# A change to a kernel

A Trainium2 kernel in raw Bass. Each change is traced through the code before it is run; then its result is given, and at the end why.

## The inputs

From the reference program:

~~~python
kernel_name = 'mk_seq_postln_d2_jaxref_r8_2f73bf'
~~~

The reference program's inputs, by name, type and shape:

~~~text
L0_attn_x: float32 [4, 1024, 128]
L0_attn_w_qkv: float32 [128, 384]
L0_attn_b_qkv: float32 [384]
L0_attn_w_proj: float32 [128, 128]
L0_attn_b_proj: float32 [128]
L0_ffn_Wr: float32 [128, 8]
L0_ffn_br: float32 [8]
L0_ffn_W1: float32 [8, 128, 512]
L0_ffn_b1: float32 [8, 512]
L0_ffn_W2: float32 [8, 512, 128]
L0_ffn_b2: float32 [8, 128]
L1_attn_Wq: float32 [128, 128]
L1_attn_bq: float32 [128]
L1_attn_Wk: float32 [128, 128]
L1_attn_bk: float32 [128]
L1_attn_Wv: float32 [128, 128]
L1_attn_bv: float32 [128]
L1_attn_Wo: float32 [128, 128]
L1_attn_bo: float32 [128]
L1_ffn_router_w: float32 [32, 128]
L1_ffn_router_bias: float32 [32]
L1_ffn_gate_w: float32 [32, 128, 128]
L1_ffn_up_w: float32 [32, 128, 128]
L1_ffn_down_w: float32 [32, 128, 128]
L1_ffn_sgate_w: float32 [512, 128]
L1_ffn_sup_w: float32 [512, 128]
L1_ffn_sdown_w: float32 [128, 512]
~~~

## The kernel

This version passes the check below. Parts that the changes do not touch are left out, as marked.

~~~python
import numpy as np
from collections import deque, namedtuple
from contextlib import ExitStack
import concourse.bass as bass
from concourse import mybir
fp32 = mybir.dt.float32
bf16 = mybir.dt.bfloat16
i32 = mybir.dt.int32
u32 = mybir.dt.uint32
ALU = mybir.AluOpType
ACT = mybir.ActivationFunctionType
AX = mybir.AxisListType
P = 128
BATCH, SEQ, C = 4, 1024, 128
N = BATCH * SEQ
TILES = N // P
TB = SEQ // P
HALF = 512
HEADS, HD = 16, 8
# ... lines 20 to 30 left out
GH = 4
STEPS = BATCH * HEADS // GH
# ... lines 33 to 42 left out
class Order:
    def __init__(self, engine, sem, base=0):
        self.engine, self.sem, self.base, self.count = engine, sem, base, 0
    def done(self, instruction):
        self.count += 1
        instruction.then_inc(self.sem, 1)
        self.engine.wait_ge(self.sem, self.base + self.count)
class Later:
    def __init__(self, engine, sem, count=0):
        self.engine, self.sem, self.count = engine, sem, count
    def mark(self, instruction):
        self.count += 1
        instruction.then_inc(self.sem, 1)
    def ready(self):
        self.engine.wait_ge(self.sem, self.count)
# ... lines 58 to 63 left out
def wait_past(engine, sem, count):
    if not isinstance(count, int) or count > 0:
        engine.wait_ge(sem, count)
AHEAD, AHEAD1 = 2, 2
class Spaced:
    def __init__(self, pool, landed):
        self.pool, self.landed, self.count = pool, landed, 0
    def start(self, **transfer):
        lap, u = divmod(self.count, len(self.landed))
# ... lines 73 to 75 left out
        self.count += 1
def wait_landed(engine, landed, count):
    ahead = len(landed)
    for u in range(ahead):
        if count > u:
            engine.wait_ge(landed[u], (count + ahead - 1 - u) // ahead * 16)
# ... lines 82 to 92 left out
def stage_setup(nc, G, I):
    with ExitStack() as ctx:
        M = Mem(nc, ctx)
        filled, shaped = M.sem("filled"), M.sem("shaped")
        G.spent = M.sems
        with nc.Block() as block:
            @block.gpsimd
            def _(pool):
                pool.memset(G.ident[:], 0.0).then_inc(filled, 1)
# ... lines 102 to 117 left out
                pool.affine_select(out=G.ident[:], in_=G.ident[:], compare_op=ALU.not_equal, fill=1.0,
                                   base=0, pattern=[[-1, P]], channel_multiplier=1).then_inc(shaped, 1)
                pool.affine_select(out=G.before_b[:], in_=G.before_b[:], compare_op=ALU.is_gt, fill=0.0,
                                   base=0, pattern=[[1, P]], channel_multiplier=-1).then_inc(shaped, 1)
                pool.wait_ge(shaped, 2)
def emit_clear(engine, dst, value, cleared):
    rows, width = dst.shape
    each = rows // P
    return engine.dma_start(dst.rearrange("(p s) c -> p s c", s=each),
                            value[:, None, :].to_broadcast([P, each, width])).then_inc(cleared, 16)
# ... lines 128 to 149 left out
def stage_linear_attention(nc, G, I, R):
    NORMED = 0
    KV = 2 * C
    OUT = C + HEADS
    PER_BANK = HALF // OUT
    with ExitStack() as ctx:
# ... lines 156 to 185 left out
        B = G.bank
# ... lines 187 to 195 left out
        with nc.Block() as block:
            @block.sync
            def _(sp):
# ... lines 199 to 207 left out
                for b in range(BATCH):
                    sp.dma_start(G.x_rows[:, b * TB:(b + 1) * TB, :],
# ... lines 210 to 213 left out
                def keep(i):
                    sp.wait_ge(norm_done, i + 1)
                    sp.dma_start(G.x_rows[:, tiles(i), :], x_new[:]).then_inc(x_kept, 16)
# ... lines 217 to 226 left out
            def _(pe):
# ... lines 228 to 253 left out
                def turn(rows, psum_done):
                    for t in range(TB):
                        mm = pe.transpose(B[TURNED[t // 4]][:, (t % 4) * P:(t % 4 + 1) * P], rows[:, t, :], G.ident[:])
# ... lines 257 to 265 left out
                def back(i, before, more):
                    pe.wait_ge(heads_done, i * 2 + 2)
                    pe.wait_ge(qT_done, i * 2 + 2)
                    for t in range(TB):
                        at = (t % PER_BANK) * OUT
                        mm = pe.matmul(B[t // PER_BANK][:, at:at + OUT], qT[:, t * P:(t + 1) * P], kv_heads[:],
                                       start=(at == 0), stop=True, skip_group_check=True)
# ... lines 273 to 305 left out
            def _(act):
# ... lines 307 to 343 left out
            def _(pool):
# ... lines 345 to 347 left out
                for i in range(BATCH):
                    pool.tensor_tensor(G.x_rows[:, tiles(i), :], G.x_rows[:, tiles(i), :],
                                       bproj[:, None, :].to_broadcast([P, TB, C]), ALU.add).then_inc(xb_done, 1)
                @repeat(pool, BATCH)
                def _(i):
# ... lines 353 to 357 left out
            def _(dve):
# ... lines 359 to 394 left out
                def early_choice():
# ... lines 396 to 398 left out
                    R.vec_count = order.count
                def back(i, before, more):
# ... lines 401 to 418 left out
                    for c in range(2):
                        dve.wait_ge(y_done, i * 2 + c + 1)
                        dve.tensor_tensor(y[:, 4 * c:4 * c + 4, :], B[1 + c][:].rearrange("p (t n) -> p t n", t=4),
                                          G.x_rows[:, bass.ds(i * TB + 4 * c, 4), :], ALU.add).then_inc(y_taken, 1)
# ... lines 423 to 439 left out
                    assert order.count == STEPS_A
# ... lines 441 to 448 left out
        self.E, self.K, self.G = experts, chosen, G
# ... lines 450 to 525 left out
def stage_route0(nc, G, I, R, W, S):
    BITS = 30
    with ExitStack() as ctx:
# ... lines 529 to 534 left out
        count, tried, spread = M.sb("count", [P, 3], bf16), M.sb("tried", [P, 3]), M.sb("spread", [P, E0])
# ... lines 536 to 555 left out
        B = G.bank
        over = lambda v: v[:, None, :].to_broadcast([P, TILES, E0])
        with nc.Block() as block:
            @block.sync
            def _(sp):
# ... lines 561 to 570 left out
            def _(pool):
# ... lines 572 to 585 left out
            def _(act):
# ... lines 587 to 591 left out
            def _(pe):
# ... lines 593 to 595 left out
                for c in range(2):
                    mm = pe.transpose(B[0][:, c * P:(c + 1) * P], flat[:, c * P:(c + 1) * P], G.ident[:])
                mm.then_inc(gateT_psum, 1)
                for i in range(BITS // 2):
                    pe.wait_ge(cnt_in, i + 1)
                    pe.matmul(B[1][:, 0:3], same_expert[:], count[:], start=True, stop=True).then_inc(cnt_out, 1)
# ... lines 602 to 619 left out
            def _(dve):
# ... lines 621 to 635 left out
                for i in range(BITS // 2):
                    for j in range(3):
                        last = dve.tensor_scalar(compared[:, j], gateT[:], tried[:, j:j + 1], None, ALU.is_ge, ALU.add,
                                                 accum_out=count[:, j:j + 1])
# ... lines 640 to 702 left out
def stage_experts0(nc, G, I, S, W):
    HC = H0 // P
    ST = SLOTS0 // P
    FIRST = min(SLOTS0, HALF)
    PARTS = ((0, FIRST), (FIRST, SLOTS0))
    RING = 3
    with ExitStack() as ctx:
# ... lines 710 to 712 left out
        rows = [M.sb(f"rows_{v}", [P, ST, C]) for v in ring]
# ... lines 714 to 719 left out
        B = G.bank
        with nc.Block() as block:
            @block.gpsimd
            def _(pool):
                spaced = Spaced(pool, landed)
                for e in range(E0):
                    if e >= RING:
                        pool.wait_ge(xT_psum, e - RING + 1)
                    for s in range(ST):
                        spaced.start(out=rows[e % RING][:, s, :], out_offset=None, in_=G.x_dram,
# ... lines 730 to 732 left out
            def _(sp):
# ... lines 734 to 748 left out
            def _(pe):
                def turn(e):
# ... lines 751 to 753 left out
                    for s in range(ST):
                        c, at = divmod(s * P, HALF)
                        mm = pe.transpose(B[c][:, at:at + P], rows[e % RING][:, s, :], G.ident[:])
                    mm.then_inc(xT_psum, 1)
                turn(0)
                for e in range(E0):
# ... lines 760 to 776 left out
                    for s in range(ST):
                        n, at = divmod(s * C, HALF)
                        for c in range(HC):
                            if s == 0:
                                pe.wait_ge(h_done, e * HC + c + 1)
                            mm = pe.matmul(B[6 + n][:, at:at + C], hT[:, c, s * P:(s + 1) * P], w2[u][:, c, :],
                                           start=(c == 0 and at == 0), stop=(c == HC - 1), skip_group_check=True)
                    mm.then_inc(y_psum, 1)
            @block.scalar
            def _(act):
# ... lines 787 to 806 left out
            def _(dve):
# ... lines 808 to 818 left out
LOAD_PARTS = 4
def emit_combine_load(sp, b, got, here, expert_out, choices):
    rows, part = SEQ * choices, SEQ * choices // LOAD_PARTS
    for q in range(LOAD_PARTS):
        t = slice(q * TB // LOAD_PARTS, (q + 1) * TB // LOAD_PARTS)
        sp.dma_start(got[:, t].rearrange("p t k c -> p t (k c)"),
                     expert_out[bass.ds(b * rows + q * part, part), :]
# ... lines 826 to 828 left out
def max_units():
    units = []
    for qt in range(TB):
        for seg in range(qt // 4 + 1):
            width = min(HALF, (qt + 1) * P - seg * HALF)
            heads = max(1, min(GH, HALF // width))
            if qt == 0:
                heads = 2
            units += [(qt, seg, h, heads, width) for h in range(0, GH, heads)]
    return units + ["maxima"]
EXP_UNITS = [(c, j) for c in range(2) for j in range(4 * c + 4)]
MAX_UNITS = max_units()
SLOTS = len(EXP_UNITS)
# ... lines 842 to 871 left out
        for side, operand in enumerate((G.qa[b], G.ka[b])):
# ... lines 873 to 876 left out
EARLIEST_FREE = (STEPS - 3) % BUFS
# ... lines 878 to 880 left out
def emit_load_direct(sp, G, Q, which, part):
    heads = Q.parts[which][0:GH * HD, part, :]
    rows = (G.qa, G.ka)[which][0]
    for copy in range(3):
        first = (copy * 3 * HD + part) if which == 0 else (part * 3 * HD + copy)
        sp.dma_start(rows[first:first + 3 * HD - 2:3], heads).then_inc(G.here[0], 16)
# ... lines 887 to 903 left out
def step_plan():
    def flags(n):
        return n == 0, n + 1 < STEPS, n + 2 < STEPS
    count = lambda n: sum(map(len, schedule(*flags(n))))
    base = [len(MAX_UNITS) + EARLY]
    for n in range(STEPS):
        base.append(base[-1] + count(n))
    return flags, base
def run_steps(engine, body):
    flags, base = step_plan()
    for n in range(STEPS):
        body(Step(n, n % BUFS, n // BUFS), base[n], base[n] % 2, flags(n))
    return base[STEPS]
QUARTERS = 4
BATCH_SLOTS = QUARTERS * SLOTS
Finish = namedtuple("Finish", "turn_att proj moments scale each turn_new logits softmax exp choose count place pick scatter paced")
LATER = Finish(turn_att=(12, 13), proj=(15, 16), moments=(18, 24), scale=26, each=2, turn_new=(28, 30), logits=32,
               softmax=(34, 35), exp=36, choose=(38, 45), count=45, place=(47, 49), pick=(50, 60), scatter=52, paced=4 * TB)
AT_ONCE = Finish(turn_att=(4, 5), proj=(7, 8), moments=(10, 12), scale=14, each=4, turn_new=(15, 16), logits=18,
                 softmax=(20, 20), exp=21, choose=(22, 27), count=27, place=(29, 30), pick=(31, 42), scatter=32, paced=12)
FINISH = {0: LATER, 1: LATER, 2: AT_ONCE}
QKV_UNITS = [("turn_x", 0), ("turn_x", 1), ("q", 0), ("k", 0), ("q", 1), ("k", 1), ("v", 0), ("v", 1)]
FINISH_UNITS = [("turn_att", 0), ("turn_att", 1), ("proj", 0), ("proj", 1), ("turn_new", 0), ("turn_new", 1),
                ("logits", 0), ("count", 0)]
QKV_AT, SCALE_AT, PARTS_AT, REST_AT = 4, 1, (11, 12, 14, 15), (12, 13, 15, 16)
GU_FROM = 3 * QUARTERS - 1
BIAS_AT, GATHER_AT, COMBINE_AT, MOMENTS_AT, NORM_AT = 3, 5, 22, (26, 31), 32
def side_units():
    at = {}
    for b in range(BATCH):
        if b + 1 < BATCH:
            for n, (kind, c) in enumerate(QKV_UNITS):
                at[b * BATCH_SLOTS + QKV_AT + n] = kind, b + 1, c
        if b:
            f, base = FINISH[b - 1], b * BATCH_SLOTS
            for kind, slots in (("turn_att", f.turn_att), ("proj", f.proj), ("turn_new", f.turn_new),
                                ("logits", (f.logits,)), ("count", (f.count,))):
                for c, r in enumerate(slots):
                    assert base + r not in at
                    at[base + r] = kind, b - 1, c
    return at
SIDE_AT = side_units()
SIDE_ORDER = ([(kind, 0, c) for kind, c in QKV_UNITS] + [SIDE_AT[g] for g in sorted(SIDE_AT)]
              + [(kind, BATCH - 1, c) for kind, c in FINISH_UNITS])
SIDE_NO = {unit: n for n, unit in enumerate(SIDE_ORDER)}
def out_numbers():
    flags, base = step_plan()
    numbers = {}
    for n in range(1, STEPS):
        work = [what for slot in schedule(*flags(n)) for what in slot]
        numbers[n - 1] = base[n] + work.index(("out", -1, 0))
    return numbers
OUT_NO = out_numbers()
FIRST_UNITS, FIRST_BANKS = 6, 4
def in_second_bank(unit):
    kind, b, c = unit
    return b == BATCH - 1 and c == 1 and kind in ("turn_att", "proj", "turn_new")
SECOND_MOMENTS_AT = 26
class Chain:
    def __init__(self, M, G):
        self.G, self.bank = G, G.bank[7]
        self.w_q, self.w_k, self.w_v, self.w_o = [M.sb(f"w{x}_sb", [P, C]) for x in "qkvo"]
        self.b_q, self.b_k = M.sb("bq1_sb", [P, 1]), M.sb("bk1_sb", [P, 1])
        self.b_v, self.b_o = M.sb("bv1_sb", [P, C]), M.sb("bo_sb", [P, C])
        self.w_r, self.b_r = M.sb("wr1_sb", [P, E1]), M.sb("br1_sb", [P, E1])
        self.xT = M.sb("side_xT", [P, SEQ])
        self.stats, self.mv = M.sb("side_stats", [P, TB, 6]), M.sb("side_mv", [P, TB, 2])
        self.var_eps, self.less_mean, self.rstd, self.shift = [
            [M.sb(f"{name}_{x}", [P, TB]) for x in "qr"] for name in ("var_eps", "less_mean", "rstd", "shift")]
        self.att = [M.sb(f"att{u}", [P, TB, HEADS // GH, GH * HD]) for u in range(2)]
        self.attT = M.sb("attT_sb", [P, SEQ])
        self.logits, self.prob = M.sb("logits1", [P, TB, E1]), M.sb("prob1", [P, TB, E1])
        self.total = M.sb("total1", [P, TB])
        self.top, self.top_at = M.sb("top1", [P, TB, 8]), M.sb("top_at1", [P, TB, 8], u32)
        self.onehot = M.sb("onehot1", [P, K1, TB, E1], bf16)
        self.member, self.mask = M.sb("member1", [P, TB, E1], bf16), M.sb("mask1", [P, TB, E1], bf16)
        self.by_expert, self.scanned = M.sb("by_expert1", [P, E1, TB]), M.sb("scanned1", [P, E1, TB])
        self.goes_on = M.sb("goes_on1", [P, E1, TB])
        self.position, self.picked = M.sb("position1", [P, TB, E1]), M.sb("picked1", [P, TB, E1])
        self.start0, self.start, self.start_b = M.sb("start0", [P, E1]), M.sb("start1", [P, E1]), M.sb("start_b", [P, E1])
        self.tiles, self.delta = M.sb("part_tiles", [P, 2, E1 + 1]), M.sb("delta", [P, 2, E1])
        self.end_row = M.sb("end_row", [1, 2, E1], i32)
        self.is_expert = self.onehot[:].rearrange("p k t e -> p (k t) e")
        self.moved = self.attT[:].rearrange("p (j e) -> p j e", e=E1)
        self.move = M.sb("move", [P, TB * K1])
        self.tiles_i, self.tiles_f = M.sb("tiles_i", [P, E1], i32), M.sb("tiles_f", [P, E1])
        self.ends, self.skipped, self.compared = M.sb("ends", [P, E1]), M.sb("skipped", [P, E1]), M.sb("cmp", [P, E1])
        self.table = M.sb("table", [P, 2, 2])
        self.table_done, self.dense_done = M.sem("table_done"), M.sem("dense_done")
        self.ends_done, self.ends_cleared, self.tiles_blank = M.sem("ends_done"), M.sem("ends_cleared"), M.sem("tiles_blank")
        self.weights = M.sem("side_weights")
        self.side, self.side_read = M.sem("side"), M.sem("side_read")
        self.steps, self.start_set = M.sem("side_steps"), M.sem("start_set")
        self.var_done, self.norm_done, self.scaled = [
            [M.sem(f"{name}_{x}") for x in "qr"] for name in ("var_done", "norm_done", "scaled")]
        self.rstd_done = [M.sem(f"rstd_done_{x}") for x in "qr"]
        self.biased = M.sem("biased")
        self.exp_in, self.exp_out, self.to_count = M.sem("exp_in1"), M.sem("exp_out1"), M.sem("to_count1")
        self.rows_ready = M.sem("rows_ready")
        self.scattered = [M.sem(f"scattered{u}") for u in range(2)]
        self.xT_kept = M.sem("xT_kept")
    def x(self, b):
        return self.G.x_rows[:, tiles(b), :]
    def bank_of(self, unit):
        kind, b, c = unit
        n = SIDE_NO[unit]
        if n < FIRST_UNITS:
            return self.G.bank[n % FIRST_BANKS]
        return self.G.bank[6] if in_second_bank(unit) else self.bank
    def read_past(self, engine, unit):
        engine.wait_ge(self.side_read, SIDE_NO[unit] + 1)
    def written(self, engine, unit):
        engine.wait_ge(self.side, SIDE_NO[unit] + 1)
def emit_chain_weights(sp, S, I):
    for dst, name in ((S.w_q, "Wq"), (S.w_k, "Wk"), (S.w_v, "Wv"), (S.b_q, "bq"), (S.b_k, "bk"),
                      (S.w_o, "Wo"), (S.w_r, "Wr1")):
        sp.dma_start(dst[:], I[name]).then_inc(S.weights, 16)
    for dst, name in ((S.b_v, "bv"), (S.b_o, "bo"), (S.b_r, "br1")):
# ... lines 1022 to 1027 stand in the diff
    no = SIDE_NO[unit]
    if in_second_bank(unit):
        pe.wait_ge(S.side_read, no - 1)
    elif no >= FIRST_UNITS:
        pe.wait_ge(S.side_read, no)
    elif no >= FIRST_BANKS:
        pe.wait_ge(S.side_read, no - FIRST_BANKS + 1)
    half = range(4 * c, 4 * c + 4)
    if kind == "turn_x":
        pe.wait_ge(S.scaled[0], b * TB + 4 * c + 4)
        for t in half:
            mm = pe.transpose(bank[:, (t % 4) * P:(t % 4 + 1) * P], G.x_rows[:, b * TB + t, :], G.ident[:])
    elif kind in ("q", "k"):
        S.read_past(pe, ("turn_x", b, c))
        mm = pe.matmul(bank, (S.w_q if kind == "q" else S.w_k)[:], S.xT[:, c * HALF:(c + 1) * HALF], start=True, stop=True)
    elif kind == "v":
        for t in half:
            mm = pe.matmul(bank[:, (t % 4) * P:(t % 4 + 1) * P], S.xT[:, t * P:(t + 1) * P], S.w_v[:],
                           start=(t % 4 == 0), stop=True, skip_group_check=True)
    elif kind == "turn_att":
        if b + 1 < BATCH:
            pe.wait_ge(Q.small_read, OUT_NO[(b + 1) * QUARTERS - 1] + 1)
        for t in half:
            mm = pe.transpose(bank[:, (t % 4) * P:(t % 4 + 1) * P], S.att[b % 2][:, t].rearrange("p g e -> p (g e)"), G.ident[:])
    elif kind == "proj":
        S.read_past(pe, ("turn_att", b, 1) if b == BATCH - 1 else ("turn_att", b, c))
        for t in half:
            mm = pe.matmul(bank[:, (t % 4) * C:(t % 4 + 1) * C], S.attT[:, t * P:(t + 1) * P], S.w_o[:],
                           start=(t % 4 == 0), stop=True, skip_group_check=True)
    elif kind == "turn_new":
        pe.wait_ge(S.scaled[1], (b + 1) * TB if b == BATCH - 1 else b * TB + 4 * c + 4)
        for t in half:
            mm = pe.transpose(bank[:, (t % 4) * P:(t % 4 + 1) * P], G.x_rows[:, b * TB + t, :], G.ident[:])
    elif kind == "logits":
        S.read_past(pe, ("turn_new", b, 1))
        for t in range(TB):
            mm = pe.matmul(bank[:, t * E1:(t + 1) * E1], S.xT[:, t * P:(t + 1) * P], S.w_r[:],
                           start=(t == 0), stop=True, skip_group_check=True)
    else:
        pe.wait_ge(S.to_count, b + 1)
        flat = S.mask[:].rearrange("p t e -> p (t e)")
        pe.matmul(bank[:, 0:TB * E1], G.before_b[:], flat, start=True, stop=True, skip_group_check=True)
        mm = pe.matmul(bank[:, TB * E1:2 * TB * E1], G.ones_b[:], flat, start=False, stop=True, skip_group_check=True)
    mm.then_inc(S.side, 1)
def emit_side_scalar(act, S, Q, unit):
    kind, b, c = unit
    half = slice(c * HALF, (c + 1) * HALF)
    S.written(act, unit)
    if kind == "turn_x":
        if b > 2:
            act.wait_ge(S.xT_kept, (b - 2) * 16)
        act.activation(S.xT[:, half], S.bank_of(unit), ACT.Copy).then_inc(S.side_read, 1)
    elif kind == "turn_new":
        if b:
            act.wait_ge(S.xT_kept, b * 16)
        act.activation(S.xT[:, half], S.bank_of(unit), ACT.Copy).then_inc(S.side_read, 1)
    elif kind == "turn_att":
        if b == BATCH - 1:
            act.wait_ge(S.dense_done, 2)
        act.activation(S.attT[:, half], S.bank_of(unit), ACT.Copy).then_inc(S.side_read, 1)
    elif kind == "q":
        if b:
            act.wait_ge(Q.part_done[0], b * 3)
        act.activation(Q.full[0][:, half], S.bank_of(unit), ACT.Identity, bias=Q.b_q_scaled[:], scale=SCORE_SCALE).then_inc(S.side_read, 1)
    elif kind == "k":
        if b:
            act.wait_ge(Q.part_done[1], b * 3)
        act.activation(Q.full[1][:, half], S.bank_of(unit), ACT.Identity, bias=S.b_k[:]).then_inc(S.side_read, 1)
def emit_scale(act, S, x, b, y, first, count):
    act.wait_ge(S.norm_done[x], b + 1)
    for t in range(first, first + count):
        act.activation(S.G.x_rows[:, b * TB + t, :], y(t), ACT.Identity, bias=S.shift[x][:, t:t + 1],
                       scale=S.rstd[x][:, t:t + 1]).then_inc(S.scaled[x], 1)
def emit_part(act, S, Q, s, b, j):
    if j == 0:
        S.read_past(act, ("qk"[s], b, 1))
        if b:
            act.wait_ge(Q.parts_kept, b * 96)
    else:
        act.wait_ge(Q.rest_done[s], b + 1)
# ... lines 1108 to 1128 left out
    G = S.G
# ... lines 1130 to 1147 left out
    G, got = S.G, Q.got
# ... lines 1149 to 1152 left out
    before = (b - 1) * 4
# ... lines 1154 to 1158 left out
    G = S.G
# ... lines 1160 to 1167 left out
def load_ends(nc, S, part, first, last, which):
    _, at = nc.values_load_multi_w_load_instructions(
        S.end_row[0:1, part, first:last], engines=(which,), min_val=0, max_val=E1 * REGION - P,
        skip_runtime_bounds_check_because="a region holds one row for each token and two tiles more")
    return at
# ... lines 1173 to 1202 left out
def emit_side_vector(dve, S, Q, unit):
    kind, b, c = unit
    bank = S.bank_of(unit)
    S.written(dve, unit)
    if kind == "v":
        rows = Q.v_rows[b % 2]
        if b >= 2:
            dve.wait_ge(Q.widened, (b - 1) * QUARTERS)
        for t in range(4):
            last = dve.tensor_tensor(rows[:, :, 4 * c + t, :, 0:HD],
                                     bank[:, t * P:(t + 1) * P].rearrange("p (g h e) -> p g h e", g=HEADS // GH, h=GH),
                                     S.b_v[:].rearrange("p (g h e) -> p g h e", g=HEADS // GH, h=GH), ALU.add)
        last.then_inc(S.side_read, 1)
    elif kind == "proj":
        dve.wait_ge(S.biased, b + 1)
        x = S.G.x_rows[:, b * TB + 4 * c:b * TB + 4 * c + 4, :]
        dve.tensor_tensor(x, bank.rearrange("p (t n) -> p t n", t=4), x, ALU.add).then_inc(S.side_read, 1)
    elif kind == "logits":
        dve.tensor_tensor(S.logits[:], bank[:, 0:TB * E1].rearrange("p (t e) -> p t e", e=E1),
                          S.b_r[:, None, :].to_broadcast([P, TB, E1]), ALU.add).then_inc(S.side_read, 1)
# ... lines 1223 to 1272 left out
def place(dve, S, order, b):
    flat = lambda x: x[:].rearrange("p e t -> p (e t)")
    S.written(dve, ("count", b, 0))
    order.mark(dve.tensor_copy(S.by_expert[:], S.bank[:, TB * E1:2 * TB * E1].rearrange("p (t e) -> p e t", e=E1)))
# ... lines 1277 to 1288 left out
    dve.tensor_tensor(S.position[:], S.bank[:, 0:TB * E1].rearrange("p (t e) -> p t e", e=E1),
                      S.by_expert[:].rearrange("p e t -> p t e"), ALU.add).then_inc(S.side_read, 1)
    yield
    S.read_past(dve, ("count", b, 0))
def pick(dve, S, order, b):
    G = S.G
# ... lines 1295 to 1381 left out
    G, wide = S.G, [P, TB * K1, E1]
# ... lines 1383 to 1400 left out
class Queue:
# ... lines 1402 to 1405 left out
    def advance(self, count):
        for _ in range(count):
# ... lines 1408 to 1415 left out
class Qkv:
    def __init__(self, M, room):
        taken = 0
        def take(width):
            nonlocal taken
            taken += width
            return room[:, taken - width:taken]
        self.got = take(TB * K0 * C).rearrange("p (t k c) -> p t k c", t=TB, k=K0)
        self.full = [take(SEQ) for _ in range(2)]
        self.parts = [take(3 * SEQ // 2).bitcast(bf16).rearrange("p (j n) -> p j n", j=3) for _ in range(2)]
# ... lines 1426 to 1433 left out
def stage_attention(nc, G, I, S):
    with ExitStack() as ctx:
# ... lines 1436 to 1449 left out
        PS, B = G.psum, G.bank
        Q.small_read = small_read
        SMALL, OUT = (4, 5), 6
        _, base_of = step_plan()
# ... lines 1454 to 1458 left out
        with nc.Block() as block:
            @block.sync
            def _(sp):
                def keep_parts(b):
                    for j in range(3):
                        for s, store in enumerate((G.q_steps, G.k_steps)):
                            sp.wait_ge(Q.part_done[s], b * 3 + j + 1)
                            sp.dma_start(store[b * QUARTERS:(b + 1) * QUARTERS, j], Q.parts[s][:, j, :]).then_inc(Q.parts_kept, 16)
# ... lines 1467 to 1476 left out
                def body(s, base, odd, flags):
                    first, more, more2 = flags
                    b, quarter = divmod(s.n, QUARTERS)
                    if more2:
                        if not first:
                            sp.wait_ge(pv, s.n * SLOTS)
                        sp.wait_ge(Q.parts_kept, ((s.n + 2) // QUARTERS + 1) * 96)
# ... lines 1484 to 1487 left out
                    if s.n == QUARTERS:
# ... lines 1489 to 1496 left out
                    if s.n == STEPS - 3:
                        sp.wait_ge(S.ends_done, 1)
                        emit_clear_ends(nc, sp, G, S, 0)
                    if s.n == STEPS - 2:
                        sp.wait_ge(pv, (STEPS - 2) * SLOTS)
# ... lines 1502 to 1504 left out
                    if b and quarter == QUARTERS - 1:
# ... lines 1506 to 1509 left out
            def _(pool):
# ... lines 1511 to 1527 left out
                def widen(n):
                    S.read_past(pool, ("v", n // QUARTERS, 1))
                    if n >= BUFS:
                        pool.wait_ge(pv, (n - BUFS + 1) * SLOTS)
                    pool.tensor_copy(v_wide[n % BUFS][:, :, :, PAD:PAD + HD + 1],
                                     Q.v_rows[n // QUARTERS % 2][:, n % QUARTERS]).then_inc(Q.widened, 1)
# ... lines 1534 to 1545 left out
                for g in range(STEPS * SLOTS):
                    b, r = divmod(g, BATCH_SLOTS)
                    if r % SLOTS == 0 and g // SLOTS + 1 < STEPS:
                        widen(g // SLOTS + 1)
# ... lines 1550 to 1560 left out
                    if b + 2 < BATCH and r == COMBINE_AT:
                        pool.wait_ge(split, b * QUARTERS + r // SLOTS + 2)
                        emit_combine0(pool, S, Q, b + 2)
                    if b + 2 < BATCH and r == NORM_AT:
                        emit_norm(pool, S, 0, b + 2)
                    if b:
                        finish(b - 1, r, g)
                    if b >= 2:
                        finish(b - 2, r + BATCH_SLOTS, g)
                    if b + 1 == BATCH and r == BIAS_AT + SLOTS:
                        emit_bias(pool, S, b)
            @block.tensor
            def _(pe):
                pe.wait_ge(S.weights, 11 * 16)
                for kind, c in QKV_UNITS:
                    emit_side_tensor(pe, S, Q, (kind, 0, c))
                pe.wait_ge(G.mask_rows_here, 2 * BUFS * 16)
                pe.wait_ge(G.ones_here, BUFS * 16)
                pe.wait_ge(rows_done, 1)
                def emit_small(number, odd, s, what):
                    kind, ahead, u = what
                    bank = B[SMALL[odd]]
                    if number >= 2:
                        pe.wait_ge(small_read, number - 1)
                    if kind == "out":
                        pe.wait_ge(out_read, s.n + ahead + 1)
                        for t in range(4):
                            mm = pe.transpose(bank[:, t * P:(t + 1) * P], outT[(s.n + ahead) % 2][:, t * P:(t + 1) * P], G.ident[:])
                    elif u == "maxima":
                        pe.wait_ge(small_read, number)
                        pe.wait_ge(neg_done, s.n + ahead + 1)
                        mm = pe.transpose(bank[0:TB * GH, 0:P], neg_max[:], G.ident[:])
                    else:
                        b = (s.buf + ahead) % BUFS
                        qt, seg, h0, heads, width = u
                        if u == MAX_UNITS[0]:
                            t = s.next(ahead) if ahead else s
                            pe.wait_ge(here[b], loads_until(t))
                        diagonal = seg * HALF + width == (qt + 1) * P
                        plain = width - P if diagonal else width
                        for h in range(heads):
                            if plain:
                                mm = pe.matmul(bank[:, h * width:h * width + plain], qa[b][0:ROWS_MAX, h0 + h, qt * P:(qt + 1) * P],
                                               ka[b][0:ROWS_MAX, h0 + h, seg * HALF:seg * HALF + plain],
                                               start=(h == 0), stop=True, skip_group_check=True)
                            if diagonal:
                                mm = pe.matmul(bank[:, h * width + plain:(h + 1) * width],
                                               qa[b][0:ROWS_DIAGONAL, h0 + h, qt * P:(qt + 1) * P],
                                               ka[b][0:ROWS_DIAGONAL, h0 + h, qt * P:(qt + 1) * P],
                                               start=(h == 0 and plain == 0), stop=True, skip_group_check=True)
                    mm.then_inc(small, 1)
                def emit_scores(s, k, pair):
                    c, j = EXP_UNITS[k]
                    q0 = max(c * HALF, j * P)
                    if k or s.n:
                        pe.wait_ge(exps, s.n * (2 * SLOTS) + 2 * k + pair - 1)
                    for h in (2 * pair, 2 * pair + 1):
                        out = B[h][:, 0:(c + 1) * HALF - q0]
                        plain = q0 + P if q0 == j * P else q0
                        if plain < (c + 1) * HALF:
                            mm = pe.matmul(out[:, plain - q0:], ka[s.buf][0:ROWS_ALL, h, j * P:(j + 1) * P],
                                           qa[s.buf][0:ROWS_ALL, h, plain:(c + 1) * HALF], start=True, stop=True,
                                           skip_group_check=True)
                        if plain > q0:
                            mm = pe.matmul(out[:, 0:P], ka[s.buf][0:ROWS_DIAGONAL, h, j * P:(j + 1) * P],
                                           qa[s.buf][0:ROWS_DIAGONAL, h, q0:plain], start=(plain == (c + 1) * HALF), stop=True,
                                           skip_group_check=True)
                    mm.then_inc(scores, 1)
                def emit_pv(s, k):
                    c, j = EXP_UNITS[k]
                    q0 = max(c * HALF, j * P)
                    pe.wait_ge(exps, s.n * (2 * SLOTS) + 2 * k + 2)
                    if k == 0:
                        pe.wait_ge(Q.widened, s.n + 1)
                        if s.n:
                            pe.wait_ge(out_read, s.n)
                    for h in range(GH):
                        mm = pe.matmul(B[OUT][32 * h:32 * (h + 1), q0 - c * HALF:HALF],
                                       v_wide[s.buf][:, j, h, PAD * (1 - c):PAD * (1 - c) + 32],
                                       probs[k % PRING][:, h, 0:(c + 1) * HALF - q0],
                                       start=(k == 0), stop=(k == SLOTS - 1), skip_group_check=True)
                    mm.then_inc(pv, 1)
                number = 0
                for s, units in ((Step(0, 0, 0), MAX_UNITS), (Step(1, 1, 0), MAX_UNITS[:EARLY])):
# ... lines 1645 to 1650 stand in the diff
                    for k, slot in enumerate(schedule(*flags)):
                        behind = []
                        if slot and slot[-1][2] == "maxima":
                            slot, behind = slot[:-1], slot[-1:]
                        apart = [slot[:len(slot) // 3], slot[len(slot) // 3:2 * len(slot) // 3], slot[2 * len(slot) // 3:]]
                        for part, pair in zip(apart, (0, 1, None)):
                            for what in part:
                                emit_small(base + n, (odd + n) % 2, s, what)
# ... lines 1659 to 1670 stand in the diff
                            emit_side_tensor(pe, S, Q, SIDE_AT[s.n * SLOTS + k])
                base = run_steps(pe, body)
                last = Step(STEPS - 1, (STEPS - 1) % BUFS, 0)
                emit_pv(last, SLOTS - 1)
                emit_small(base, base % 2, last, ("out", 0, 0))
            @block.scalar
            def _(act):
                act.wait_ge(S.weights, 11 * 16)
                act.wait_ge(Q.bias_scaled, 1)
                emit_scale(act, S, 0, 0, Q.y, 0, TB)
                for kind, c in QKV_UNITS:
                    if kind != "v":
                        emit_side_scalar(act, S, Q, (kind, 0, c))
                for j in range(2):
                    for s in range(2):
                        emit_part(act, S, Q, s, 0, j)
                    act.wait_ge(Q.part_done[1], j + 1)
                    emit_load_direct(act, G, Q, 1, j)
                act.wait_ge(Q.part_done[1], 3)
                emit_load_direct(act, G, Q, 1, 2)
                def emit_out(n):
                    act.wait_ge(pv, (n + 1) * SLOTS)
                    if n >= 2:
                        act.wait_ge(small, base_of[n])
                    act.activation(outT[n % 2][:], B[OUT], ACT.Copy).then_inc(out_read, 1)
                def beside(g):
                    b, r = divmod(g, BATCH_SLOTS)
                    if g - 1 in SIDE_AT and SIDE_AT[g - 1][0] in ("turn_x", "q", "k", "turn_att", "turn_new"):
                        emit_side_scalar(act, S, Q, SIDE_AT[g - 1])
                    if b + 1 < BATCH and SCALE_AT <= r < SCALE_AT + 4:
                        emit_scale(act, S, 0, b + 1, Q.y, 2 * (r - SCALE_AT), 2)
                    if b + 1 < BATCH and r in PARTS_AT:
                        n = PARTS_AT.index(r)
                        emit_part(act, S, Q, n % 2, b + 1, n // 2)
                    if b:
                        f = FINISH[b - 1]
                        if f.scale <= r < f.scale + TB // f.each:
                            emit_scale(act, S, 1, b - 1, lambda t: G.x_rows[:, (b - 1) * TB + t, :], f.each * (r - f.scale), f.each)
                        if r == f.exp:
                            emit_exp1(act, S, b - 1)
                def body(s, base, odd, flags):
                    for k in range(SLOTS):
                        c, j = EXP_UNITS[k]
                        q0 = max(c * HALF, j * P)
                        w = (c + 1) * HALF - q0
                        if k >= PRING or not flags[0]:
                            act.wait_ge(pv, s.n * SLOTS + k - PRING + 1)
                        for pair in range(2):
                            act.wait_ge(scores, s.n * (2 * SLOTS) + 2 * k + pair + 1)
                            act.activation(probs[k % PRING][:, 2 * pair:2 * pair + 2, 0:w],
                                           PS[:, 2 * pair:2 * pair + 2, 0:w], ACT.Exp).then_inc(exps, 1)
                            if pair == 0:
                                beside(s.n * SLOTS + k)
                        if k == 0 and not flags[0]:
                            emit_out(s.n - 1)
                run_steps(act, body)
                emit_out(STEPS - 1)
            @block.vector
            def _(dve):
                order = Later(dve, S.steps)
                queue = Queue()
                dve.memset(B[OUT], 0.0).then_inc(rows_done, 1)
                dve.wait_ge(S.weights, 11 * 16)
                dve.tensor_scalar(Q.b_q_scaled[:], S.b_q[:], SCORE_SCALE, None, ALU.mult).then_inc(Q.bias_scaled, 1)
                for u in range(2):
                    dve.memset(Q.v_rows[u][:], 1.0).then_inc(Q.ones_set, 1)
                for b in range(BUFS):
                    dve.memset(v_wide[b][:], 0.0).then_inc(blanked, 1)
                for q in range(TB // 2):
                    combine_pair(dve, S, Q, order, 0, q)
                queue.add(aggregate(dve, S, order, 0, 0))
                queue.drain()
                dve.wait_ge(Q.ones_set, 2)
                for s in range(2):
                    emit_rest(dve, S, Q, s, 0)
                for s in range(2):
                    emit_last_part(dve, S, Q, s, 0)
                for c in range(2):
                    emit_side_vector(dve, S, Q, ("v", 0, c))
                dve.wait_ge(preset, 1)
# ... lines 1751 to 1753 left out
                def emit_small(number, odd, s, what, order):
                    kind, ahead, u = what
                    bank = B[SMALL[odd]]
                    dve.wait_ge(small, number + 1)
                    if kind == "out":
                        v = bank.rearrange("p (t h c e) -> p t h c e", t=4, h=GH, c=2)
                        n = s.n + ahead
                        b, g = divmod(n, QUARTERS)
# ... lines 1762 to 1770 left out
                    elif u == "maxima":
                        order.done(dve.tensor_copy(max_parts[:, 0, :], bank[0:TB * GH, 0:P]))
                        dve.tensor_tensor(max_rest[:], bank[0:TB * GH, 0:P], max_parts[:, 0, :], ALU.subtract).then_inc(small_read, 1)
# ... lines 1774 to 1776 left out
                    else:
                        qt, seg, h0, heads, width = u
                        dve.tensor_reduce(maxima[:, seg, h0:h0 + heads, qt],
                                          bank[:, 0:heads * width].rearrange("p (h k) -> p h k", h=heads),
# ... lines 1781 to 1801 left out
                def begin(b, r):
                    f = FINISH[b]
                    if r == f.moments[0]:
                        queue.add(measure(dve, S, order, 1, b, lambda t: G.x_rows[:, b * TB + t, :]))
# ... lines 1806 to 1822 left out
                def body(s, base, odd, flags):
                    n = 0
                    for k, slot in enumerate(schedule(*flags)):
                        g = s.n * SLOTS + k
# ... lines 1827 to 1835 left out
                        read = g - 1 in SIDE_AT and SIDE_AT[g - 1][0] in ("v", "proj", "logits")
                        for m, what in enumerate(slot):
                            emit_small(base + n, (odd + n) % 2, s, what, small_order)
                            n += 1
                            if read and m == min(1, len(slot) - 1):
                                emit_side_vector(dve, S, Q, SIDE_AT[g - 1])
# ... lines 1842 to 1845 left out
                        if read:
                            emit_side_vector(dve, S, Q, SIDE_AT[g - 1])
# ... lines 1848 to 1852 left out
                emit_small(base, base % 2, Step(STEPS - 1, 0, 0), ("out", 0, 0), small_order)
                dve.wait_ge(small_read, base + 1)
                S.steps_so_far = order.count
# ... lines 1856 to 1858 left out
HALF_TILES = TB // 2
class Ffn:
    def __init__(self, M, G, S):
        self.G, self.S = G, S
# ... lines 1863 to 1871 left out
FT, RING = 4, 4
# ... lines 1873 to 1888 left out
def stage_experts1(nc, G, I, S, F, out):
    with ExitStack() as ctx:
# ... lines 1891 to 1894 left out
        rows = [M.sb(f"g_rows{v}", [P, FT, C]) for v in range(RING)]
# ... lines 1896 to 1902 left out
        pair_landed = [[M.sem(f"pair_landed{v}_{q}") for q in range(2)] for v in range(GOT_RING)]
# ... lines 1904 to 1911 left out
        B = G.bank
        XT_BANK, HT_BANK, Y_BANK, OUT_BANK = B[0], B[3], B[4], B[5]
        GU = G.psum[:, 1:3, :].rearrange("p b (s x h) -> p (b s) x h", s=2, x=2)
        x_last = lambda t: G.x_rows[:, LAST * TB + t, :]
# ... lines 1916 to 1928 left out
        with nc.Block() as block:
            @block.sync
            def _(sp):
                def load(n):
# ... lines 1933 to 1936 left out
                    _, at = nc.values_load_multi_w_load_instructions(
# ... lines 1938 to 1940 left out
                    for t in range(FT):
                        sp.dma_start(rows[v][:, t, :], G.sorted1[bass.ds(at[t] * P, P), :]).then_inc(here[v], 16)
# ... lines 1943 to 1972 left out
                for first, last in ((0, HALF_TILES - 1), (HALF_TILES - 1, HALF_TILES)):
                    at = TILES - HALF_TILES
                    sp.wait_ge(norm_done, at + last)
                    sp.dma_start(out[LAST, HALF + first * P:HALF + last * P, :].rearrange("(t p) c -> p t c", p=P),
                                 acc[:, at + first:at + last, :]).then_inc(stored, 16)
                sp.wait_ge(stored, (HALVES + 1) * 16)
            @block.tensor
            def _(pe):
                experts = {}
                def load_experts(n):
                    part, g = divmod(n, PART_GROUPS)
                    pe.wait_ge(table_read, part + 1)
                    _, values = nc.values_load_multi_w_load_instructions(
                        tile_tab[0:1, part, g * FT:(g + 2) * FT], engines=(mybir.EngineType.PE,),
                        min_val=0, max_val=E1 - 1, skip_runtime_bounds_check_because=
                        "the tables count experts up from 0 and take the minimum with E1 - 1")
                    experts[n], experts[n + 1] = values[:FT], values[FT:]
                def emit_table(part):
                    pe.wait_ge(S.table_done, part + 1)
                    for c in range(2):
                        mm = pe.matmul(OUT_BANK[0:1, c * P:(c + 1) * P], S.table[:, part, c:c + 1], G.ident[:],
                                       start=(c == 0), stop=True, skip_group_check=True)
                    mm.then_inc(table_psum, 1)
                def emit_xT(n):
# ... lines 1997 to 1999 left out
                    for s in range(FT):
                        mm = pe.transpose(XT_BANK[:, s * P:(s + 1) * P], rows[v][:, s, :], G.ident[:])
                    mm.then_inc(xT_psum, 1)
                def emit_group(n):
                    pe.wait_ge(xT_done, n + 1)
                    wait_past(pe, h_done, n)
                    for s in range(FT):
                        at = (s % 2) * 2 * H1
                        mm = pe.matmul(B[1 + s // 2][:, at:at + 2 * H1], xT[n % 2][:, s * P:(s + 1) * P],
# ... lines 2009 to 2011 left out
                def emit_hT(n):
                    pe.wait_ge(h_done, n + 1)
                    wait_past(pe, hT_done, n)
                    for s in range(FT):
                        mm = pe.transpose(HT_BANK[:, s * P:(s + 1) * P], h[n % 2][:, s * H1:(s + 1) * H1], G.ident[:])
# ... lines 2017 to 2024 left out
                def emit_chunk(i, c):
                    m = chunk_unit(i, c)
                    pe.wait_ge(h_done, max(m - 1, GROUPS))
                    for bank, w in zip(gate_up(m), (F.w_g, F.w_u)):
                        mm = pe.matmul(bank, w[:, c * P:(c + 1) * P], F.xT(i), start=True, stop=True)
# ... lines 2030 to 2047 left out
                for n in range(GROUPS):
# ... lines 2049 to 2051 left out
                    if n == COUNT_AT:
                        emit_chain("count", 0)
# ... lines 2054 to 2084 left out
            def _(act):
# ... lines 2086 to 2151 left out
            def _(dve):
# ... lines 2153 to 2173 left out
                def emit_sums(i, q):
# ... lines 2175 to 2178 left out
                    for k in range(K1):
                        for t in (2 * q, 2 * q + 1):
                            at = i * HALF_TILES + t
                            last = dve.scalar_tensor_tensor(out=acc[:, at, :], in0=got[i % GOT_RING][:, t, k, :],
                                                            scalar=G.gate1[:, at, k:k + 1],
                                                            in1=acc[:, at, :] if k else G.x_rows[:, at, :], op0=ALU.mult, op1=ALU.add)
# ... lines 2185 to 2202 left out
                def emit_tile(i, t):
                    at = i * HALF_TILES + t
                    dve.wait_ge(tile_landed[t], K1 * 16)
                    for k in range(K1):
                        order.done(dve.scalar_tensor_tensor(out=acc[:, at, :], in0=got[i % GOT_RING][:, t, k, :],
                                                            scalar=G.gate1[:, at, k:k + 1],
                                                            in1=acc[:, at, :] if k else G.x_rows[:, at, :], op0=ALU.mult, op1=ALU.add))
                        if k == 0:
                            order.done(dve.tensor_tensor(acc[:, at, :], OUT_BANK[:, t * C:(t + 1) * C], acc[:, at, :], ALU.add))
                    order.done(dve.bn_stats(stats[:, t, :], acc[:, at, :]))
# ... lines 2213 to 2275 left out
            def _(pool):
                spaced, gathers = Spaced(pool, landed), Spaced(pool, got_landed)
                def gather(i, t, k):
                    at = i * HALF_TILES + t
                    transfer = dict(out=got[i % GOT_RING][:, t, k, :], out_offset=None, in_=G.expert_out1[i // BATCH],
                                    in_offset=bass.IndirectOffsetOnAxis(ap=G.dense1[:, at, k:k + 1], axis=0),
# ... lines 2282 to 2287 left out
                def emit_rstd(i, first, last):
                    part, no = slice(first, last), i + (first > 0)
                    pool.wait_ge(var_done, i + 1 if i < HALVES - 1 else i + last)
                    pool.tensor_tensor(rstd[:, i, part], var_eps[:, i, part], G.minus_half[:, part], ALU.pow).then_inc(rstd_done, 1)
                    pool.wait_ge(rstd_done, no + 1)
# ... lines 2293 to 2322 left out
def build(nc, I, out):
    G = Shared()
    with ExitStack() as ctx:
        M = Mem(nc, ctx)
        G.psum = ctx.enter_context(nc.psum_tensor("psum", [P, 8, HALF], fp32))
        G.bank = [G.psum[:, b, :] for b in range(8)]
        G.x_rows = M.sb("x_rows", [P, TILES, C])
        G.blank = M.sb("blank", [P, C])
        G.ident, G.ones = M.sb("ident", [P, P]), M.sb("ones_sb", [P, P])
        G.ones_b, G.before_b = M.sb("ones_b", [P, P], bf16), M.sb("before_b", [P, P], bf16)
        G.lane_b, G.tile_after_b = M.sb("lane_b", [P, P], bf16), M.sb("tile_after_b", [P, TILES], bf16)
        G.var_ready, G.rstd_ready = M.sem("var_ready"), M.sem("rstd_ready")
        G.steps, G.product_done = M.sem("steps"), M.sem("product_done")
        G.cleared = M.sem("cleared")
        G.minus_half = M.sb("minus_half", [P, TILES])
        G.q_steps = nc.dram_tensor("q_steps", [STEPS, 3, GH * HD, SEQ], bf16, kind="Internal").ap()
        G.k_steps = nc.dram_tensor("k_steps", [STEPS, 3, GH * HD, SEQ], bf16, kind="Internal").ap()
        G.xT_dram = nc.dram_tensor("xT_dram", [P, N], fp32, kind="Internal").ap()
        G.x_dram = nc.dram_tensor("x_dram", [N, C], fp32, kind="Internal").ap()
        G.sorted1 = nc.dram_tensor("sorted1", [ROWS1, C], fp32, kind="Internal").ap()
        G.expert_out1 = [nc.dram_tensor(f"expert_out1_{part}", [PART_TILES * P, C], fp32, kind="Internal").ap() for part in range(2)]
        G.expert_out0 = nc.dram_tensor("expert_out0", [E0 * SLOTS0, C], fp32, kind="Internal").ap()
        G.iota_e, G.iota_p = M.sb("iota_e", [P, E1]), M.sb("iota_p", [P, 2])
        G.iota_eb = M.sb("iota_eb", [P, E1], bf16)
        G.logits0 = M.sb("logits0", [P, TILES, E0])
        stage_setup(nc, G, I)
        G.gate0 = M.sb("gate0", [P, TILES, K0])
        G.token0, G.to_row0 = M.sb("token0", [P, SLOT_TILES], u32), M.sb("to_row0", [P, TILES, K0], u32)
        S = Chain(M, G)
        G.gate1, G.to_row1 = M.sb("gate1", [P, TILES, K1]), M.sb("to_row1", [P, TILES, K1], u32)
        G.chosen1, G.row1 = M.sb("chosen1", [P, TILES, K1], bf16), M.sb("row1", [P, TILES, K1])
        G.dense1 = M.sb("dense1", [P, TILES, K1], u32)
        G.w_gu, G.w_down, G.experts_loaded = M.sb("w_gu", [P, E1 * 2 * H1]), M.sb("w_down", [P, E1 * C]), M.sem("experts_loaded")
        G.ones_here, G.mask_rows_here = M.sem("ones_here"), M.sem("mask_rows_here")
        G.here = [M.sem(f"operands_here{b}") for b in range(BUFS)]
# ... lines 2358 to 2373 left out
        G.acc = M.sb("acc", [P, TILES, C])
        F = Ffn(M, G, S)
        stage_experts1(nc, G, I, S, F, out)
def alibi_rows():
# ... lines 2378 to 2381 left out
    for _ in range(3):
        parts.append(value.astype(bfloat))
        value = value - parts[-1].astype(np.float32)
    rows = np.stack(parts, 1).reshape(HEADS // GH, GH, 3, SEQ).transpose(0, 2, 1, 3).reshape(HEADS // GH, 3, GH * SEQ)
    rows = np.concatenate([rows, np.ones_like(rows), np.zeros_like(rows)], 1)
    return np.tile(rows, (BATCH, 1, 1))
# ... lines 2388 to 2426 left out
    I = {k[3:]: nc.dram_tensor(k, a.shape, mybir.dt.from_np(a.dtype), kind="ExternalInput").ap()
         for k, a in arrays.items()}
# ... lines 2429 to 2432 left out
~~~

## The check

Each version is built for the chip and then run in the instruction-level simulator with its race detector on. The run must end, and the outputs must be finite and agree with the reference within bounds. A version can fail by a data race, a semaphore race, a deadlock, NaN or inf, wrong values, a read of memory that it has not written, or a refusal by the build. The simulator fills memory that was never written with NaN and refuses most reads of bytes that still belong to an earlier tile.

## Change 1, to the kernel above

~~~diff
--- before.py
+++ after.py
@@ -1022,6 +1022,10 @@
         sp.dma_start(dst[:], I[name].to_broadcast(list(dst.shape))).then_inc(S.weights, 16)
     sp.dma_start(S.goes_on[:].rearrange("p e t -> p (e t)"),
                  I["c_goes_on1"].to_broadcast([P, E1 * TB])).then_inc(S.weights, 16)
+def emit_filler(pe, S, bank, count, width):
+    for _ in range(count):
+        pe.matmul(bank[:, 0:width], S.G.ident[:], S.G.x_rows[:, (BATCH - 1) * TB:, :].rearrange("p t c -> p (t c)")[:, 0:width],
+                  start=True, stop=True)
 def emit_side_tensor(pe, S, Q, unit):
     kind, b, c = unit
     G, bank = S.G, S.bank_of(unit)
@@ -1645,6 +1649,10 @@
                     for u in units:
                         emit_small(number, number % 2, s, ("max", 0, u))
                         number += 1
+                def fill(g):
+                    no = max(SIDE_NO[SIDE_AT[at]] for at in SIDE_AT if at < g)
+                    pe.wait_ge(S.side_read, no + 1)
+                    emit_filler(pe, S, S.bank, 1, P)
                 def body(s, base, odd, flags):
                     pe.wait_ge(max_here[s.buf], s.used * 48 + 48)
                     n = 0
@@ -1659,12 +1667,16 @@
                                 n += 1
                             if pair is not None:
                                 emit_scores(s, k, pair)
+                                if s.n >= STEPS - QUARTERS and k < 2:
+                                    fill(s.n * SLOTS + k)
                         if k:
                             emit_pv(s, k - 1)
                         elif not flags[0]:
                             before = Step(s.n - 1, (s.buf - 1) % BUFS, 0)
                             emit_pv(before, SLOTS - 1)
                         for what in behind:
+                            if s.n >= STEPS - QUARTERS - 1:
+                                fill(s.n * SLOTS + k)
                             emit_small(base + n, (odd + n) % 2, s, what)
                             n += 1
                         if s.n * SLOTS + k in SIDE_AT:
~~~

### Trace

1. Hunks, in order.
 - `emit_filler`: matmul into `bank[:, 0:width]`, stationary `G.ident`, moving the first `width` columns of batch 3 of `G.x_rows`; no increment.
 - `fill(g)`: PE waits `S.side_read >= no + 1`, with `no` the highest side unit placed before `g`, then one 128-wide filler into `S.bank` (bank 7).
 - In `body`: a fill after each score pair when `s.n >= 12 and k < 2`.
 - In `behind`: a fill before the `maxima` transpose when `s.n >= 11`.

2. Operands. `ident` is [128,128] fp32; the moving slice is tile 24, [128,128] fp32; the output is 512 B of one bank. These are legal TensorE operands, and both buffers were written in earlier stages.

3. Does the filler clobber bank 7 data? Units placed before `g` are emitted before the fill, since `emit_side_tensor` ends the slot. Exactly `no + 1` units exist then, so `side_read >= no + 1` means all were read. Later bank 7 units come from PE too, and the Trainium skill on PSUM says matmuls start and complete in program order. Each bank 7 group begins with `start`, so the filler leaves nothing behind.

4. Slot numbers. `EXP_UNITS` has 4 + 8 = 12 entries, so SLOTS = 12, BATCH_SLOTS = 48 and STEPS = 16. Step 12 starts at g = 144. Batch 3 side units use `AT_ONCE`: 148, 149, 151, 152, 159, 160, 162, 171. Batch 2's last unit is `count` of batch 1 at 96 + 45 = 141.

5. First trip, g = 144, pair 0. The largest placement below 144 is 141, so PE waits until `("count", 1, 0)` is read. Its reader is `place` on VectorE: the copy into `by_expert`, a left-out middle, then the `position` add with `then_inc(S.side_read, 1)`. Old code needed that read only before 148, where `turn_att` waits `side_read >= no`.

6. When does VectorE reach that add? `LATER.place = (47, 49)` counts from slot 96, giving 143 to 145. `softmax=(20, 20)` followed by `exp=21` suggests the second number is an inclusive last slot. Even the hurried `AT_ONCE.place = (29, 30)` spans two slots. So the read belongs to slot 144 or 145. Queue pacing is left out, so the exact point is inferred.

7. Can VectorE get through slot 144 while PE stands at the fill? MAX_UNITS holds 2+2+4+4+5+6+8+8 = 39 units plus maxima; with `out` that is 41 smalls over 12 slots, about 3 each. PE issues `slot[:len(slot) // 3]` before pair 0, about one. VectorE's `emit_small` does `dve.wait_ge(small, number + 1)` for every small of the slot. The second and third sit behind PE's fill. If the `position` add comes after them or in slot 145, VectorE waits on `small`, PE waits on `side_read`, and neither moves.

8. Same pattern at `maxima` in step 11: a fill at k = 10 or 11 would need `count` read before the small that VectorE needs. The schedule is left out, so this stays open. ScalarE-read units are easier: `beside(g)` needs only pair 0's scores, which are already issued before the first fill.

9. Is tile 24 stable under the filler? `emit_bias(pool, S, b)` for batch 3 runs at r == 15, g = 159. `proj` adds the bank to `x` after waiting `S.biased`, so the bias must be in those rows; the body is left out. Fills at g = 156 and 157 precede it, and 168 and 169 follow. Before 168, PE's printed Pool wait is at most `Q.widened >= 14`, met by work from before the bias. `widen(15)` is waited on only in step 15. So no printed line orders the bias write before the fill's read in step 14. A data race is likely if the run gets that far.

10. Weighing. Two faults stand. The stall arises at g = 144, before the bias at 159, so it would be met first; it rests on `place` reading `count` in its later slots, which its constants indicate but the left-out queue lines decide. The race on tile 24 is second. Forecast: PE and VectorE block each other at the start of step 12, with a race as the main alternative.

Verdict before the run: it deadlocks (chance of passing: 14 in 100).

### Result

The version failed with a data race.

~~~text
RaceCondition: Single-core race (core 0)
READ(x_rows) without proper synchronization with prior op WRITE(x_rows) which is Pool instruction #252, but this READ is only synchronized with Pool instructions through #248.
Prior Instruction I-3313 :  PL TensorTensor wait:S[side]>=34 out=[dt.float32@x_rows_set+3072:[[4096, 128], [1, 1024]]] in=[dt.float32@x_rows_set+3072:[[4096, 128], [1, 1024]], dt.float32@bo_sb_set:[[128, 128], [0, 8], [1, 128]]] op=AluOpType.add  update:S[biased]++1
Current Instruction I-7760 :  PE Matmult wait:S[side_read]>=55 out=[dt.float32@psum_set+3584:[[4096, 128], [1, 128]]] in=[dt.float32@x_rows_set+3072:[[4096, 128], [1, 128]], dt.float32@ident_set:[[128, 128], [1, 128]]] start_tensor_calc=True stop_tensor_calc=True tile_size=(128, 128) tile_position=(0, 0) 
~~~

## Trying a fix

Step 9 found it: Pool #252 is batch 3's bias add, the PE matmul is a filler reading tile 24. PE's `side_read>=55` covers side units through `logits`, not `biased`. The fixed `G.ident` as moving operand removes this read, and every earlier fill's overlap with that write.

~~~diff
--- before.py
+++ after.py
@@ -1025,6 +1025,5 @@
 def emit_filler(pe, S, bank, count, width):
     for _ in range(count):
-        pe.matmul(bank[:, 0:width], S.G.ident[:], S.G.x_rows[:, (BATCH - 1) * TB:, :].rearrange("p t c -> p (t c)")[:, 0:width],
-                  start=True, stop=True)
+        pe.matmul(bank[:, 0:width], S.G.ident[:], S.G.ident[:, 0:width], start=True, stop=True)
 def emit_side_tensor(pe, S, Q, unit):
     kind, b, c = unit
~~~

The filler now reads only `ident`, built in setup and already read by PE transposes here, so no writer in this stage meets it. The width stays 128 and bank 7 keeps its waits. No semaphore or space is added. The remaining risk is a stall at a later fill, chiefly the last ones needing `side_read>=56`; `place` at slots 173 to 174 should supply that before the `maxima` of step 14. Chance of passing: 88 in 100.

The patched version passed the check.

The run confirms that no reported race, stall or wrong value remains with `ident` as the moving operand; the patched version was not run on a chip. The patch cures the fault and adds no order. It gives up the x_rows operand, and with it any width above 128, which the one printed call, passing `P`, does not use. `S.w_q`, loaded before PE's `S.weights` wait, could serve as the operand instead; that was not tried.

## Why change 1 failed

A wait orders PE only after the work its count covers and after what that work had itself waited for. A `side_read` count covers the ScalarE and VectorE readers. Through `logits` of batch 2, which is what 55 counts, those readers had waited at most for `biased >= 3`; batch 3's bias add is awaited with `biased >= 4`, in `proj` of batch 3, a later unit. Before the change, `dve.wait_ge(S.biased, b + 1)` in `proj` protected the bias rows.

Only the checker objects: the filler's product is never read, and later bank 7 matmul groups begin with `start=True`, which overwrites, as the Trainium skill on PSUM states for `first_mm`; the transposes there print no `start`, but in the kernel above they already follow matmuls into that bank. A torn read reaches no output.

The trace in hindsight. Step 9 reached the cause; step 10 ranked it below a stall that did not happen. The faulty link is step 7: "If the `position` add comes after them or in slot 145". The condition was never derived; step 10 admitted that left-out lines decide it, yet still ranked the stall first. Step 6 read `place = (47, 49)` as putting the read at 144 or 145, while the same numbers start `place` at 143, before the first fill of step 12; the printed lines do not force the later slot.

By contrast, the race needed no such guess about a slot: bias at 159, fills after it, and, in the printed lines, `S.biased` waited on by VectorE alone. On that ground the race belonged first. The reported read stands later in PE's queue than the fill at g = 144, so that fill had been passed.

Step 9 named only 168 and 169 as the later fills; the `maxima` fill of step 13 fits the reported wait too if its slot is 163 or later. Its remark that the fills at 156 and 157 precede the bias rests on slot numbers, which by themselves do not order PE and Pool. Step 3's "Each bank 7 group begins with `start`" is printed for the matmul units only, not for the transposes. The patched version keeps every fill and wait and passed, so the suspected stall is absent there as well.

To carry over. When a filler or dummy matmul borrows a live buffer as operand, check every write of those bytes on other engines that may still be to come, even if the filler's result is discarded. Either some wait of the filler's engine, direct or through other engines, must order the write before the read, or the writer must wait for the read. Rank a race derived from printed waits above a stall that hangs on an unproved "if".
